# A change to a kernel

A Trainium2 kernel in Tile for eight cores. Each change is traced through the code before it is run; then its result is given, and at the end why.

## The inputs

From the reference program:

~~~python
kernel_name = 'mk_conv_preact_d2_conv_nchw128_485cb5'
~~~

The reference program's inputs, by name, type and shape, before any split over the cores:

~~~text
x: bfloat16 [16, 128, 128, 128]
L0_conv_w_in: bfloat16 [256, 128]
L0_conv_b_in: bfloat16 [256]
L0_conv_kg_w1: bfloat16 [256, 256]
L0_conv_kg_b1: bfloat16 [256]
L0_conv_kg_w2: bfloat16 [2304, 256]
L0_conv_kg_b2: bfloat16 [2304]
L0_conv_w_out: bfloat16 [128, 256]
L0_conv_b_out: bfloat16 [128]
L1_conv_freq_mask: bfloat16 [1, 128, 1, 1]
L1_conv_amp_w: bfloat16 [128, 128]
L1_conv_amp_b: bfloat16 [128]
L1_conv_phase_w: bfloat16 [128, 128]
L1_conv_phase_b: bfloat16 [128]
~~~

## The kernel

This version passes the check below. Parts that the changes do not touch are left out, as marked.

~~~python
import numpy as np
from concourse import mybir, bass
from concourse.libnrt import PhysicalAddress, get_dma_mask_from_physical
from concourse.replica_groups import logical_to_physical_core_id
BF = mybir.dt.bfloat16
F32 = mybir.dt.float32
AF = mybir.ActivationFunctionType
ALU = mybir.AluOpType
AX = mybir.AxisListType
ET = mybir.EngineType
NI, C, HID, NT = 16, 128, 256, 9
RPC, W = 16, 128
PX = RPC * W
NB, NU = 2, 12
GN_EPS = 1e-5
ALL8 = [list(range(8))]
BATCHES = [(0, 2), (2, 5), (5, 10), (10, 16)]
RING = 10
def input_shard_spec():
    return {}
def _constants():
    k = np.arange(128)
# ... lines 23 to 36 left out
                def val(h, w):
                    hh, ww = 16 * r + h + dy - 1, w + dx - 1
                    return 0.0 if (0 <= hh < 128 and 0 <= ww < 128) else -1.0
# ... lines 40 to 46 left out
def kernel(tc, ins, outs):
    nc = tc.nc
    ins = {k: v[tuple(slice(None) for _ in v.shape)] for k, v in ins.items()}
# ... lines 50 to 56 left out
    with ExitStack() as es:
        P = lambda name, bufs, **kw: es.enter_context(tc.tile_pool(name=name, bufs=bufs, **kw))
        cp = P("const", 1)
        wk = P("work", 2)
        sm = P("small", 2)
        pc = P("pc", 5, space=bass.MemoryType.PSUM)
        po = P("po", 2, space=bass.MemoryType.PSUM)
        ps = P("ps", 1, space=bass.MemoryType.PSUM)
        dp = P("dram", 1, space=bass.MemoryType.DRAM)
        def small(shape, dt, name, tag=None, bufs=None):
            kw = {} if bufs is None else {"bufs": bufs}
            return sm.tile(shape, dt, name=name, tag=tag or name, **kw)
        def psmall(name):
            return ps.tile([128, 512], F32, name=name, tag="ps")
        E_TOP, E_BOT = ((pid + 7) % 8) * RPC + RPC - 1, ((pid + 1) % 8) * RPC
        xt = {}
        def load_x(i, eng, halo=True):
            xt[i] = cp.tile([128, 18, W], BF, name=f"x{i}", tag="xr", bufs=RING)
            eng.dma_start(out=xt[i][:, 1:17, :], in_=x[i, :, bass.ds(pid * RPC, RPC), :])
            if halo:
                load_halo(i, eng)
        def load_halo(i, eng):
            eng.dma_start(out=xt[i][:, 0, :], in_=x[i, :, bass.ds(E_TOP, 1), :].rearrange("c h w -> c (h w)"))
            eng.dma_start(out=xt[i][:, 17, :], in_=x[i, :, bass.ds(E_BOT, 1), :].rearrange("c h w -> c (h w)"))
        def where(i):
            for bi, (a, b) in enumerate(BATCHES):
                if a <= i < b:
                    return bi, i - a
        lst = [small([128, b - a, 3], F32, f"lst{a}", tag=f"lst{a}", bufs=1) for a, b in BATCHES]
        def xflat(i):
            return xt[i][:, 1:17, :].rearrange("p h w -> p (h w)")
        def stat_sum(i):
            bi, j = where(i)
            junk = wk.tile([128, PX], BF, name=f"jk{i}", tag="e")[:] if i < 2 else xflat(i)
            nc.vector.tensor_scalar(out=junk, in0=xflat(i), scalar1=1.0, scalar2=0.0, op0=ALU.mult, op1=ALU.add, accum_out=lst[bi][:, j, 0:1])
            tick()
        def stat_sq(i, k, dve=False):
            bi, j = where(i)
            v = xflat(i)[:, k * 1024:(k + 1) * 1024]
            acc_ = lst[bi][:, j, 1 + k:2 + k]
            if dve:
                junk = wk.tile([128, PX], BF, name=f"jk{i}_{k}", tag="e")
                nc.vector.scalar_tensor_tensor(out=junk[:, 0:1024], in0=v, scalar=1.0, in1=v, op0=ALU.mult, op1=ALU.mult, accum_out=acc_)
            else:
                junk = wk.tile([128, 1024], BF, name=f"ja{i}_{k}", tag="jq", bufs=1)
                nc.scalar.activation(out=junk[:], in_=v, func=AF.Square, accum_out=acc_)
        batch_ev = {}
        def batch_exchange(bi):
            a, b = BATCHES[bi]
            n = b - a
            every = small([128, 8, n, 3], F32, f"ev_b{bi}", tag="ev", bufs=1)
            with tc.collective(replica_groups=ALL8, shared_outs=[every[:]], sems=1) as cc:
                cc.remote_dma_broadcast_einops(every[:].rearrange("p r n k -> p r (n k)"), lst[bi][:].rearrange("p n k -> p (n k)"), remote_sem=cc.sems[0], repeat="R p f -> S p R f")
                cc.wait_inc(cc.sems[0], 16, acquire=[every[:]])
            batch_ev[bi] = every
# ... lines 112 to 115 left out
        def defer(k, f):
            due.setdefault(clock[0] + k, []).append(f)
        def next_slot():
            clock[0] += 1
            for f in due.pop(clock[0], []):
                f()
        def tick():
            while chains:
                if next(chains[0], "end") != "end":
                    return
                chains.pop(0)
        def finish_chains():
            while chains:
                tick()
        def drain():
            while due:
                next_slot()
            finish_chains()
        def rsqrt_of_var(y, g0, g1, name, n):
            v = small([128, n, 1], F32, f"v_{name}", tag=f"v{n}")
            t = small([128, n, 1], F32, f"rt_{name}", tag=f"rt{n}")
            nc.vector.tensor_tensor(out=v[:], in0=g0, in1=g0, op=ALU.mult)
            yield
            nc.vector.tensor_tensor(out=v[:], in0=g1, in1=v[:], op=ALU.subtract)
            yield
            nc.vector.tensor_scalar(out=v[:], in0=v[:], scalar1=0.0, scalar2=GN_EPS, op0=ALU.max, op1=ALU.add)
            yield
            nc.vector.tensor_scalar(out=t[:].bitcast(I32), in0=v[:].bitcast(I32), scalar1=1, scalar2=None, op0=ALU.logical_shift_right)
            yield
            nc.vector.tensor_scalar(out=y[:].bitcast(I32), in0=t[:].bitcast(I32), scalar1=-1.0, scalar2=float(0x5F3759DF), op0=ALU.mult, op1=ALU.add)
            yield
            for _ in range(2):
                nc.vector.tensor_tensor(out=t[:], in0=y[:], in1=y[:], op=ALU.mult)
                yield
                nc.vector.scalar_tensor_tensor(out=t[:], in0=t[:], scalar=-0.5, in1=v[:], op0=ALU.mult, op1=ALU.mult)
                yield
                nc.vector.scalar_tensor_tensor(out=y[:], in0=t[:], scalar=1.5, in1=y[:], op0=ALU.add, op1=ALU.mult)
                yield
        man = es.enter_context(tc.manual_schedule(engines={ET.PE, ET.Activation, ET.DVE, ET.Pool, ET.SP}))
        load_x(0, nc.sync, halo=False)
        load_x(1, nc.sync, halo=False)
        base = cp.tile([128, 4, 128], F32, name="base")
        nc.scalar.dma_start(out=base[:], in_=base_d[:, :, :])
        win = wk.tile([128, 2, C], BF, name="win", tag="yb0")
        nc.scalar.dma_start(out=win[:], in_=ins["L0_conv_w_in"].rearrange("(h o) c -> o h c", h=2))
        w1 = wk.tile([128, 2, HID], BF, name="w1", tag="yb0")
        nc.scalar.dma_start(out=w1[:], in_=ins["L0_conv_kg_w1"].rearrange("(h o) c -> o h c", h=2))
        w2 = []
        for h in range(2):
            w2.append(wk.tile([128, NT, HID], BF, name=f"w2_{h}", tag="wt"))
            nc.sync.dma_start(out=w2[h][:], in_=ins["L0_conv_kg_w2"].rearrange("(h o t) j -> o h t j", h=2, t=NT)[:, h])
        vec = cp.tile([128, 8], BF, name="vec")
        for j, (nm, n) in enumerate([("L0_conv_b_in", 2), ("L0_conv_kg_b1", 2)]):
            nc.scalar.dma_start(out=vec[:, 2 * j:2 * j + 2], in_=ins[nm].rearrange("(h p) -> p h", h=2))
        binr = cp.tile([16, HID], BF, name="binr")
        nc.gpsimd.dma_start(out=binr[:], in_=ins["L0_conv_b_in"].rearrange("(a n) -> a n", a=1).broadcast_to((16, HID)))
        def load_b2(name, eng):
            t = small([16, 2304], BF, f"b2r_{name}", tag="bk", bufs=1)
            eng.dma_start(out=t[:], in_=ins["L0_conv_kg_b2"].rearrange("(a n) -> a n", a=1).broadcast_to((16, 2304)))
            return t
        b2r0 = load_b2("b0", nc.gpsimd)
        load_halo(0, nc.sync)
        border_f = wk.tile([128, 284], F32, name="border_f", tag="x1", bufs=3)
        nc.sync.dma_start(out=border_f[:], in_=border_d[bass.ds(pid, 1), :, :].rearrange("a p f -> p (a f)"))
        mask = cp.tile([128, 2], F32, name="mask")
        nc.sync.dma_start(out=mask[:], in_=mask_d[bass.ds(pid, 1), :, :].rearrange("a p f -> p (a f)"))
        for j, nm in enumerate(["L0_conv_b_out", "L1_conv_amp_b", "L1_conv_phase_b"]):
            nc.sync.dma_start(out=vec[:, 4 + j:5 + j], in_=ins[nm].rearrange("(p a) -> p a", a=1))
        nc.sync.dma_start(out=vec[:, 7:8], in_=ins["L1_conv_freq_mask"].rearrange("a c b d -> c (a b d)"))
        wout = wk.tile([128, 2, HID], BF, name="wout", tag="x1", bufs=3)
        nc.sync.dma_start(out=wout[:, 0, :], in_=ins["L0_conv_w_out"])
        nc.sync.dma_start(out=wout[:, 1, 0:128], in_=ins["L1_conv_amp_w"])
        nc.sync.dma_start(out=wout[:, 1, 128:256], in_=ins["L1_conv_phase_w"])
        ones = cp.tile([128, 128], BF, name="ones")
        nc.vector.memset(ones[:], 1.0)
        warm = small([128, 1], F32, "warm", bufs=1)
        nc.scalar.activation(out=warm[:], in_=ones[:, 0:1], func=AF.Mish)
        bkT = [cp.tile([128, HID], BF, name=f"bkT{j}") for j in range(3)]
        for j in range(3):
            nc.vector.memset(bkT[j][:], 0.0)
        identb = cp.tile([128, 128], BF, name="identb")
        nc.vector.tensor_copy(out=identb[:], in_=base[:, 3, :])
        def transpose_blocks(dst, blocks, name, eng):
            pt = pc.tile([128, 4, 128], BF, name=name, tag="pc")
            n = len(blocks)
            for j in range(n):
                nc.tensor.transpose(pt[:, j, :], blocks[j], identb[:])
            if eng is nc.scalar:
                nc.scalar.copy(out=dst, in_=pt[:, 0:n, :])
            else:
                nc.vector.tensor_copy(out=dst, in_=pt[:, 0:n, :])
        winT = cp.tile([128, 2, 128], BF, name="winT")
        winS = cp.tile([128, 2, HID], BF, name="winS")
        w1T = cp.tile([128, 4, 128], BF, name="w1T")
        w2T = cp.tile([128, 36, 128], BF, name="w2T")
        woutT = cp.tile([128, 2, 128], BF, name="woutT")
# ... lines 212 to 226 left out
        w2v = w2T[:].rearrange("p (h jh t) o -> p jh t h o", jh=2, t=NT)
        for k in range(2):
            nc.gpsimd.tensor_scalar(out=winS[:, k, :], in0=winT[:].rearrange("p h o -> p (h o)"), scalar1=1.0 - 0.5 * k, scalar2=None, op0=ALU.mult)
        vf = cp.tile([128, 8], F32, name="vf")
        nc.vector.tensor_copy(out=vf[:], in_=vec[:])
        border = cp.tile([128, 284], BF, name="border")
        nc.vector.tensor_copy(out=border[:], in_=border_f[:])
        s_all = cp.tile([128, NI], F32, name="s_all")
        kd = {bi: dp.tile([b - a, NU, HID], BF, name=f"kd{a}") for bi, (a, b) in enumerate(BATCHES) if bi}
        bkd = {bi: dp.tile([b - a, NT, HID], BF, name=f"bkd{a}") for bi, (a, b) in enumerate(BATCHES) if bi}
        bps = {}
        def hidden(bi):
            a, b = BATCHES[bi]
            n = b - a
            nm = f"b{bi}"
            every = batch_ev[bi]
            pg = psmall(f"pg_{nm}")
            nc.tensor.matmul(pg[:, 0:24 * n], lhsT=base[:, 2, :], rhs=every[:].rearrange("p r n k -> p (r n k)"), start=True, stop=True)
            red = small([128, n, 1], F32, f"red_{nm}", tag=f"red{n}")
            nc.vector.tensor_reduce(out=red[:, :, 0], in_=every[:, :, :, 0].rearrange("p r n -> p n r"), axis=AX.X, op=ALU.add)
            g = small([128, n, 3], F32, f"g_{nm}", tag=f"g{n}")
            nc.vector.tensor_reduce(out=g[:], in_=pg[:, 0:24 * n].rearrange("p (r n k) -> p n k r", r=8, k=3), axis=AX.X, op=ALU.add)
            nc.vector.tensor_tensor(out=g[:, :, 1:2], in0=g[:, :, 1:2], in1=g[:, :, 2:3], op=ALU.add)
            s = small([128, n, 1], F32, f"s_{nm}", tag=f"s{n}")
            if bi == 0:
                for _ in rsqrt_of_var(s, g[:, :, 0:1], g[:, :, 1:2], nm, n):
                    pass
            else:
                chains.append(rsqrt_of_var(s, g[:, :, 0:1], g[:, :, 1:2], nm, n))
                for _ in range(3):
                    yield
                finish_chains()
            zf = small([128, n, 1], F32, f"zf_{nm}", tag=f"zf{n}")
            nc.vector.scalar_tensor_tensor(out=zf[:], in0=red[:], scalar=1.0 / (8 * PX), in1=g[:, :, 0:1], op0=ALU.mult, op1=ALU.subtract)
            z = small([128, n, 1], BF, f"z_{nm}", tag=f"z{n}")
            nc.vector.tensor_tensor(out=z[:], in0=zf[:], in1=s[:], op=ALU.mult)
            yield
            pp = psmall(f"pp_{nm}")
            for h in range(2):
                nc.tensor.matmul(pp[:, h * n:(h + 1) * n], lhsT=winT[:, h, :], rhs=z[:, :, 0], start=True, stop=True)
            pooled = small([128, 2, n], BF, f"pl_{nm}", tag=f"pl{n}")
            for h in range(2):
                nc.vector.tensor_scalar(out=pooled[:, h, :], in0=pp[:, h * n:(h + 1) * n], scalar1=vf[:, h:h + 1], scalar2=None, op0=ALU.add)
            zm = small([128, n, 1], BF, f"zm_{nm}", tag=f"zm{n}")
            nc.vector.scalar_tensor_tensor(out=zm[:], in0=g[:, :, 0:1], scalar=-1.0, in1=s[:], op0=ALU.mult, op1=ALU.mult)
            nc.vector.tensor_copy(out=s_all[:, a:b], in_=s[:, :, 0])
            yield
            ph = psmall(f"ph_{nm}")
            for oh in range(2):
                for jh in range(2):
                    nc.tensor.matmul(ph[:, oh * n:(oh + 1) * n], lhsT=w1T[:, jh * 2 + oh, :], rhs=pooled[:, jh, :], start=(jh == 0), stop=(jh == 1))
            yield ph, zm
        def shifted_bias(bi, zm):
            n = BATCHES[bi][1] - BATCHES[bi][0]
            pb = psmall(f"pb_b{bi}")
            nc.tensor.matmul(pb[0:n, 0:HID], lhsT=zm[:, :, 0], rhs=winT[:].rearrange("p h o -> p (h o)"), start=True, stop=True)
            bp = small([16, HID], BF, f"bp_b{bi}", tag="bp", bufs=1)
            nc.vector.tensor_tensor(out=bp[0:n, :], in0=pb[0:n, 0:HID], in1=binr[0:n, :], op=ALU.add)
            bps[bi] = bp
        def batch(bi):
            a, b = BATCHES[bi]
            n = b - a
            nm = f"b{bi}"
            for r in hidden(bi):
                if r is None:
                    yield
            ph, zm = r
            hcx = small([128, 2, n], BF, f"hcx_{nm}", tag=f"hcx{n}")
            for h in range(2):
                nc.vector.tensor_scalar(out=hcx[:, h, :], in0=ph[:, h * n:(h + 1) * n], scalar1=vf[:, 2 + h:3 + h], scalar2=0.0, op0=ALU.add, op1=ALU.max)
            b2r = b2r0 if bi == 1 else load_b2(nm, nc.gpsimd)
            yield
            shifted_bias(bi, zm)
            yield
            ksb = small([16, NU, HID], BF, f"ksb_{nm}", tag="ksb", bufs=1)
            b2v = b2r[0:1, :].rearrange("p (o t) -> p t o", t=NT)
            for t0 in range(0, NT, 2):
                nt = min(2, NT - t0)
                pk = psmall(f"pk_{nm}_{t0}")
                nc.tensor.matmul(pk[0:n, 0:nt * HID], lhsT=ones[0:1, 0:n], rhs=b2v[:, t0:t0 + nt, :], start=True, stop=False)
                for jh in range(2):
                    nc.tensor.matmul(pk[0:n, 0:nt * HID], lhsT=hcx[:, jh, :], rhs=w2v[:, jh, t0:t0 + nt], start=False, stop=(jh == 1))
                o = t0 if t0 < 6 else t0 + 3
                nc.scalar.copy(out=ksb[0:n, o:o + nt, :], in_=pk[0:n, 0:nt * HID].rearrange("p (t o) -> p t o", t=nt))
                yield
            bk = small([16, NT, HID], BF, f"bk_{nm}", tag="bk", bufs=1)
            for q, o in enumerate((0, 3, 9)):
                nc.gpsimd.tensor_tensor(out=bk[0:n, 3 * q:3 * q + 3], in0=ksb[0:n, o:o + 3], in1=bps[bi][0:n, :].rearrange("p (a o) -> p a o", a=1).broadcast_to((n, 3, HID)), op=ALU.mult)
                yield
            nc.sync.dma_start(out=bkd[bi][:], in_=bk[0:n, :, :])
            for _ in winograd(ksb[0:n], nm):
                yield
            nc.sync.dma_start(out=kd[bi][:], in_=ksb[0:n])
            yield
        def winograd(k, nm):
            n = k.shape[0]
            e02 = small([128, 3, HID], BF, f"e02_{nm}", tag="e02", bufs=1)
            nc.vector.tensor_tensor(out=e02[0:n], in0=k[:, 0:3], in1=k[:, 9:12], op=ALU.add)
            yield
            nc.vector.tensor_tensor(out=k[:, 6:9], in0=e02[0:n], in1=k[:, 3:6], op=ALU.subtract)
            yield
            nc.vector.tensor_tensor(out=k[:, 3:6], in0=e02[0:n], in1=k[:, 3:6], op=ALU.add)
        kbs = {}
        b2d = b2r0[0:1, :].rearrange("p (o t) -> p t o", t=NT)
        def kernel_bias(pts, k, t0, nt):
            nc.tensor.matmul(pts[k][:, 0:nt * HID], lhsT=ones[0:1, :], rhs=b2d[:, t0:t0 + nt, :], start=True, stop=False)
        def direct(i, hb, pts=None, tap_engines="vvvvv"):
            kb = kbs[i] = wk.tile([128, NU, HID], BF, name=f"kb{i}", tag="kb", bufs=1)
            for k, t0 in enumerate(range(0, NT, 2)):
                nt = min(2, NT - t0)
                if pts is None:
                    pt = psmall(f"pk{i}_{t0}")
                    kernel_bias([pt], 0, t0, nt)
                else:
                    pt = pts[k]
                for jh in range(2):
                    nc.tensor.matmul(pt[:, 0:nt * HID], lhsT=hb[:, jh, :], rhs=w2v[:, jh, t0:t0 + nt], start=False, stop=(jh == 1))
                o = t0 if t0 < 6 else t0 + 3
                src = pt[:, 0:nt * HID].rearrange("p (t o) -> p t o", t=nt)
                if tap_engines[k] == "v":
                    nc.vector.tensor_copy(out=kb[:, o:o + nt], in_=src)
                else:
                    nc.scalar.copy(out=kb[:, o:o + nt], in_=src)
                yield
            bk = small([16, NT, HID], BF, f"bk{i}", tag="ksb", bufs=1)
            bpv = bps[0][0:2, :].rearrange("p (a o) -> p a o", a=1).broadcast_to((2, 3, HID))
            wg = winograd(kb[:], f"d{i}")
            eng = nc.gpsimd if i else nc.vector
            def shifted(o):
                eng.tensor_tensor(out=bk[0:2, min(o, 6):min(o, 6) + 3, :], in0=kb[0:2, o:o + 3], in1=bpv, op=ALU.mult)
            next(wg)
            shifted(3)
            if i:
                yield
            for _ in wg:
                if i:
                    yield
            if i == 0:
                part = weight_tensor(0)
            for o in (0, 9):
                shifted(o)
            nc.sync.dma_start(out=bkT[i][0:NT, :], in_=bk[i:i + 1, :, :])
            if i == 0:
                weight_part(0, *part, slice(128, 256))
            yield
        wts, biases = {}, {}
        def load_kernels(i):
            bi, j = where(i)
            kbs[i] = wk.tile([128, NU, HID], BF, name=f"kb{i}", tag="kb", bufs=1)
            nc.gpsimd.dma_start(out=kbs[i][:], in_=kd[bi][j:j + 1].broadcast_to((128, NU, HID)))
            nc.gpsimd.dma_start(out=bkT[i % 3][0:NT, :], in_=bkd[bi][j])
        def weight_tensor(i):
            kb = kbs[i]
            ws = wk.tile([128, 2, HID], BF, name=f"ws{i}", tag="ws")
            nc.vector.tensor_scalar(out=ws[:], in0=winS[:], scalar1=s_all[:, i:i + 1], scalar2=None, op0=ALU.mult)
            wt = wts[i] = wk.tile([128, NU, HID], BF, name=f"wt{i}", tag="wt")
            weight_part(i, kb, ws, slice(0, 128) if i == 0 else slice(0, 256))
            return kb, ws
        def weight_part(i, kb, ws, sl):
            eng = nc.vector if i in (0, 1, 2, 3, 5, 6, 10) else nc.gpsimd
            n = sl.stop - sl.start
            for k in range(2):
                v = lambda t: t[:, :, sl].rearrange("p (u x) o -> p u x o", x=3)[:, 1:3] if k == 0 else t[:, :, sl].rearrange("p (u x) o -> p u x o", x=3)[:, 0:4:3]
                eng.tensor_tensor(out=v(wts[i]), in0=v(kb), in1=ws[:, 1 - k, sl].rearrange("p (a b o) -> p a b o", a=1, b=1).broadcast_to((128, 2, 3, n)), op=ALU.mult)
            tick()
        def weight_bias(i):
            pbias = psmall(f"pbias{i}")
            for h in range(2):
                nc.tensor.matmul(pbias[:, h:h + 1], lhsT=bkT[i % 3][:, h * 128:(h + 1) * 128], rhs=ones[:, 0:1], start=True, stop=True)
            bias = biases[i] = small([128, 2], F32, f"bias{i}", tag="bias", bufs=4)
            nc.vector.tensor_copy(out=bias[:], in_=pbias[:, 0:2])
            tick()
        ds = {}
        def xform_tiles(i):
            if i not in ds:
                ds[i] = (wk.tile([128, 16, W], BF, name=f"e{i}", tag="e"), wk.tile([128, 2, 8, W], BF, name=f"d{i}", tag="d"))
        def xform_e(i, half):
            xform_tiles(i)
            if half == 0:
                nc.vector.tensor_scalar(out=xt[i][:, 0, :], in0=xt[i][:, 0, :], scalar1=mask[:, 0:1], scalar2=None, op0=ALU.mult)
            else:
                nc.vector.tensor_scalar(out=xt[i][:, 17, :], in0=xt[i][:, 17, :], scalar1=mask[:, 1:2], scalar2=None, op0=ALU.mult)
            a = 8 * half
            nc.vector.tensor_tensor(out=ds[i][0][:, a:a + 8, :], in0=xt[i][:, a:a + 8, :], in1=xt[i][:, a + 2:a + 10, :], op=ALU.subtract)
            tick()
        def xform_d(i, u, eng):
            xform_tiles(i)
            eng.tensor_tensor(out=ds[i][1][:, u], in0=xt[i][:, 2:17:2, :], in1=xt[i][:, 1:16:2, :], op=ALU.subtract if u else ALU.add)
        hs = {}
        pend = []
        def flush_mish():
            while pend:
                i, b, h, yb = pend.pop()
                nc.scalar.activation(out=yb[:], in_=yb[:], func=AF.Mish, bias=biases[i][:, h:h + 1], scale=1.0)
                hs[i, b, h] = yb
        def output_row(yb, u, pt, sd):
            if u == 0:
                nc.vector.tensor_tensor(out=yb[:, 0:8:2, :], in0=pt[:], in1=sd[u][:], op=ALU.add)
            else:
                nc.vector.tensor_tensor(out=yb[:, 1:8:2, :], in0=sd[u][:], in1=pt[:], op=ALU.subtract)
            tick()
        def conv(i, b, h, fill=()):
            wt, (de, d12) = wts[i], ds[i]
            rows = {0: de[:, 8 * b:8 * b + 8:2, :], 3: de[:, 8 * b + 1:8 * b + 8:2, :], 1: d12[:, 0, 4 * b:4 * b + 4, :], 2: d12[:, 1, 4 * b:4 * b + 4, :]}
            hsl = slice(h * 128, (h + 1) * 128)
            yb = wk.tile([128, 8, W], BF, name=f"yb{i}_{b}_{h}", tag=f"yb{h}")
            bkt = bkT[i % 3][:, hsl]
            m = {}
            for n, u in enumerate((1, 2, 0, 3)):
                next_slot()
                pt = pc.tile([128, 4, W], F32, name=f"pc{i}_{b}_{h}_{u}", tag="pc")
                last = 2 if u in (1, 2) else None
                for k, dx in enumerate((1, 0, 2)):
                    lo, hi = max(0, 1 - dx), W - max(0, dx - 1)
                    nc.tensor.matmul(pt[:, :, lo:hi], lhsT=wt[:, u * 3 + dx, hsl], rhs=rows[u][:, :, lo + dx - 1:hi + dx - 1], start=(k == 0), stop=(k == last))
                if u in (1, 2):
                    m[u] = wk.tile([128, 4, W], BF, name=f"m{i}_{b}_{h}_{u}", tag=f"m{u}")
                    nc.scalar.copy(out=m[u][:], in_=pt[:])
                else:
                    par = 0 if u == 0 else 1
                    if u == 0 and b == 0:
                        nc.tensor.matmul(pt[:, 0, 1:W - 1], lhsT=bkt, rhs=border[:, 32:158], start=False, stop=False)
                    if u == 3 and b == NB - 1:
                        nc.tensor.matmul(pt[:, 3, 1:W - 1], lhsT=bkt, rhs=border[:, 158:284], start=False, stop=False)
                    nc.tensor.matmul(pt[:, :, 0:W:W - 1], lhsT=bkt, rhs=border[:, b * 16 + par * 8:b * 16 + par * 8 + 8].rearrange("p (a b) -> p a b", a=4), start=False, stop=True)
                    defer(1, lambda u=u, pt=pt: output_row(yb, u, pt, sd))
                if u == 0:
                    flush_mish()
                    sd = {0: wk.tile([128, 4, W], BF, name=f"s{i}_{b}_{h}", tag="s"), 3: wk.tile([128, 4, W], BF, name=f"t{i}_{b}_{h}", tag="t")}
                    nc.vector.tensor_tensor(out=sd[0][:], in0=m[1][:], in1=m[2][:], op=ALU.add)
                    tick()
                    nc.vector.tensor_tensor(out=sd[3][:], in0=m[1][:], in1=m[2][:], op=ALU.subtract)
                    tick()
                for f in fill[n]:
                    f()
            pend.append((i, b, h, yb))
        x1s, acc = {}, {}
        def outproj(i, b, j):
            if b == 0 and j == 0:
                x1s[i] = wk.tile([128, PX], BF, name=f"x1_{i}", tag="x1", bufs=3)
                acc[i] = small([128, 2, 4], F32, f"acc{i}", tag="acc", bufs=4)
            q = 2 * b + j
            pt = po.tile([128, 512], F32, name=f"po{i}_{q}", tag="po")
# ... lines 470 to 472 left out
            def residual():
                nc.vector.scalar_tensor_tensor(out=x1, in0=pt[:], scalar=vf[:, 4:5], in1=xt[i][:, 1 + 4 * q:5 + 4 * q, :].rearrange("p a b -> p (a b)"), op0=ALU.add, op1=ALU.add, accum_out=acc[i][:, 0, q:q + 1])
                tick()
            def square():
                junk = wk.tile([128, 512], BF, name=f"jq{i}_{q}", tag="jq", bufs=1)
                nc.scalar.activation(out=junk[:], in_=x1, func=AF.Square, accum_out=acc[i][:, 1, q:q + 1])
# ... lines 479 to 482 left out
            def __init__(self, i):
                self.i = i
                self.every = small([128, 8, 2, 4], F32, f"evg{i}", tag="evg", bufs=3)
                self.cm = tc.collective(replica_groups=ALL8, shared_outs=[self.every[:]], sems=1)
                self.cc = self.cm.__enter__()
            def run(self):
                cc, i, every = self.cc, self.i, self.every
                cc.remote_dma_broadcast_einops(every[:].rearrange("p r k q -> p r (k q)"), acc[i][:].rearrange("p k q -> p (k q)"), remote_sem=cc.sems[0], repeat="R p f -> S p R f")
                cc.wait_inc(cc.sems[0], 16, acquire=[every[:]])
                evs[i] = every
                self.cm.__exit__(None, None, None)
        class Output:
            def __init__(self, j):
                self.j, self.np = j, 4
                self.rv = [wk.tile([128, 7, PX // 2], BF, name=f"rv{j}_{b}", tag="recv", bufs=3) for b in range(NB)]
                self.cm = tc.collective(replica_groups=ALL8, shared_outs=[t[:] for t in self.rv], sems=self.np, stream="out", alternate_barrier_sems=True)
                self.cc = self.cm.__enter__()
# ... lines 500 to 535 left out
        def prep1(i):
            chains.append(prep_chain(i))
        def prep2(i):
            finish_chains()
            m1, sm_ = l1[i]
            pb = psmall(f"pb1_{i}")
            nc.tensor.matmul(pb[:, 0:1], lhsT=mT[:], rhs=sm_[:], start=True, stop=True)
            b1 = small([128, 1], F32, f"b1_{i}", tag="b1", bufs=3)
            l1[i] = (m1, b1)
            nc.vector.tensor_tensor(out=b1[:], in0=c1[:], in1=pb[:, 0:1], op=ALU.subtract)
        def layer1(i, q):
            m1, b1 = l1[i]
            x1 = x1s[i][:, q * 512:(q + 1) * 512]
            pt = po.tile([128, 512], F32, name=f"pl{i}_{q}", tag="po")
            nc.tensor.matmul(pt[:], lhsT=m1[:], rhs=x1, start=True, stop=True)
            r = wk.tile([128, 512], BF, name=f"r{i}_{q}", tag="r", bufs=3)
            def add():
                nc.vector.tensor_tensor(out=x1, in0=r[:], in1=x1, op=ALU.add)
                tick()
            defer(1, lambda: nc.scalar.activation(out=r[:], in_=pt[:], func=AF.Relu, bias=b1[:], scale=1.0))
            defer(2, add)
        mT = cp.tile([128, 128], F32, name="mT")
        c1 = cp.tile([128, 1], F32, name="c1")
        def static_l1():
            fm = cp.tile([128, 1], F32, name="fm")
            nc.vector.tensor_scalar(out=fm[:], in0=vf[:, 7:8], scalar1=1.0 / 128, scalar2=None, op0=ALU.mult)
            awpf = wk.tile([128, 4, 128], F32, name="awpf", tag="x1", bufs=3)
            nc.scalar.copy(out=awpf[:, 0:2, :], in_=wout[:, 1, :].rearrange("p (a n) -> p a n", a=2))
            t1 = awpf[:, 2:4, :]
            transpose_blocks(woutT[:], [wout[:, 0, h * 128:(h + 1) * 128] for h in range(2)], "twout", nc.scalar)
            yield
            pm = psmall("pm1")
            for a in range(2):
                nc.tensor.matmul(pm[:, a * 128:(a + 1) * 128], lhsT=awpf[:, a, :], rhs=base[:, a, :], start=True, stop=True)
            nc.scalar.activation(out=t1.rearrange("p a n -> p (a n)"), in_=pm[:, 0:256], func=AF.Copy, scale=fm[:, 0:1])
            yield
            pm = psmall("pm2")
            for a in range(2):
                nc.tensor.matmul(pm[:, 0:128], lhsT=base[:, a, :], rhs=t1[:, a, :], start=(a == 0), stop=(a == 1))
            nc.scalar.copy(out=mT[:], in_=pm[:, 0:128])
            abpb = cp.tile([128, 2], F32, name="abpb")
            nc.vector.tensor_scalar(out=abpb[:, 0:1], in0=vf[:, 5:6], scalar1=1.0 / 128, scalar2=None, op0=ALU.mult)
            nc.vector.tensor_scalar(out=abpb[:, 1:2], in0=vf[:, 6:7], scalar1=-1.0 / 128, scalar2=None, op0=ALU.mult)
            yield
            pm = psmall("pm3")
            for a in range(2):
                nc.tensor.matmul(pm[:, 0:1], lhsT=base[:, a, :], rhs=abpb[:, a:a + 1], start=(a == 0), stop=(a == 1))
            nc.vector.tensor_copy(out=c1[:], in_=pm[:, 0:1])
            yield
        F = lambda f, *a: (lambda: f(*a))
        xform_d(0, 0, nc.gpsimd)
        xform_d(0, 1, nc.gpsimd)
        pts = [pc.tile([128, 512], F32, name=f"pk0_{k}", tag="pc") for k in range(5)]
        for k, t0 in enumerate(range(0, NT, 2)):
            kernel_bias(pts, k, t0, min(2, NT - t0))
        for i in range(2, 5):
            for k in range(2):
                stat_sq(i, k)
        for r in hidden(0):
            pass
        ph, zm = r
        hb = []
        for img in range(2):
            hb.append(cp.tile([128, 2, 128], BF, name=f"hb{img}"))
            for h in range(2):
                nc.vector.tensor_scalar(out=hb[img][:, h, :], in0=ph[:, 2 * h + img:2 * h + img + 1].broadcast_to((128, 128)), scalar1=vf[:, 2 + h:3 + h], scalar2=0.0, op0=ALU.add, op1=ALU.max)
        shifted_bias(0, zm)
        xform_e(0, 0)
        xform_e(0, 1)
        for i in range(2, 5):
            stat_sum(i)
        for _ in direct(0, hb[0], pts, "sssss"):
            pass
        gathers = {}
        def open_stats(i):
            gathers[i] = Gather(i)
        def exchange_stats(i):
            gathers[i].run()
        def send(i):
            Output(i).send(x1s[i])
        from collections import defaultdict
        plan = [defaultdict(list) for _ in range(NI)]
        def put(i, s, *fs):
            if i < NI:
                plan[i][s].extend(fs)
        def put_steps(i, s, make, n):
            box = []
            def step():
                if not box:
                    box.append(make())
                next(box[0], None)
            for k in range(n):
                put(i + (s + k) // 16, (s + k) % 16, step)
            return i + (s + n) // 16, (s + n) % 16
        def put_stat(i, s, j):
            put(i, s, F(stat_sum, j), F(stat_sq, j, 0))
            put(i, s + 1, F(stat_sq, j, 1))
        put(0, 0, F(batch_exchange, 1))
        put(0, 0, lambda: [load_x(j, nc.sync) for j in range(5, 8)])
        put(1, 0, lambda: [load_x(j, nc.sync) for j in range(8, 10)])
        put(0, 3, F(weight_bias, 0))
        put_steps(0, 2, lambda: direct(1, hb[1], None, "sssss"), 10)
        put_steps(0, 6, static_l1, 4)
        put(0, 12, F(weight_tensor, 1))
        put(0, 14, F(weight_bias, 1))
        li, ls = put_steps(0, 6, lambda: batch(1), 20)
        put(1, 10, F(load_kernels, 2))
        put(1, 15, F(weight_tensor, 2), F(weight_bias, 2), F(load_kernels, 3))
        put_stat(0, 14, 5)
        put_stat(1, 2, 6)
        put_stat(1, 6, 7)
        put_stat(1, 13, 8)
        put_stat(2, 2, 9)
        put_steps(3, 0, lambda: batch(2), 20)
        put(4, 4, F(load_kernels, 5))
        put_stat(4, 2, 10)
        put_stat(4, 10, 11)
        put_stat(5, 2, 12)
        put_stat(5, 10, 13)
        put_stat(6, 2, 14)
        put_stat(7, 2, 15)
        put_steps(8, 0, lambda: batch(3), 20)
        put(9, 4, F(load_kernels, 10))
        for i in range(NI):
            p = i - 1
            if i > 0:
                put(i, 4, F(outproj, p, 1, 0))
                put(i, 5, F(outproj, p, 1, 1))
            if i > 1:
                put(i, 6, F(prep2, i - 2))
                for k, s in enumerate((8, 9, 10, 11)):
                    put(i, s, F(layer1, i - 2, k))
            if i > 0:
                put(i, 8, F(exchange_stats, p))
                i > 1 and put(i, 14, F(send, i - 2))
                put(i, 13 if i < NI - 1 else 11, F(prep1, p))
            if i == 2:
                put(i, 8, F(batch_exchange, 2))
            if i == 7:
                put(i, 8, F(batch_exchange, 3))
            if i + 1 < NI:
                put(i, 0 if i < 2 else 8, F(xform_d, i + 1, 0, nc.gpsimd), F(xform_d, i + 1, 1, nc.gpsimd))
                put(i, 10, F(xform_e, i + 1, 0))
                put(i, 13, F(xform_e, i + 1, 1))
            put(i, 14, F(open_stats, i))
            put(i, 12, F(outproj, i, 0, 0))
            put(i, 13, F(outproj, i, 0, 1))
            if 1 <= i and i + 9 < NI:
                put(i, 13, F(load_x, i + 9, nc.sync))
            if i in (2, 4, 5, 9):
                put(i, 13 if i in (4, 9) else 5, F(weight_tensor, i + 1))
                put(i, 14 if i in (4, 9) else 6, F(weight_bias, i + 1))
            elif 2 <= i < NI - 1:
                put(i, 0, F(weight_tensor, i + 1))
                put(i, 1, F(weight_bias, i + 1))
            if 1 < i and i + 2 < NI and i not in (3, 8):
                put(i, 14 if i in (4, 9) else 8, F(load_kernels, i + 2))
        for i in range(NI):
            for k, (b, h) in enumerate(((0, 0), (0, 1), (1, 0), (1, 1))):
                conv(i, b, h, [plan[i][4 * k + n] for n in range(4)])
        p = NI - 1
        next_slot()
        prep2(p - 1)
# ... lines 699 to 722 left out
~~~

## The check

Each version is built for the chip and then run in the instruction-level simulator with its race detector on. The run must end, and the outputs must be finite and agree with the reference within bounds. A version can fail by a data race, a semaphore race, a deadlock, NaN or inf, wrong values, a read of memory that it has not written, or a refusal by the build. The simulator fills memory that was never written with NaN and refuses most reads of bytes that still belong to an earlier tile. Tile gives a tile its slot at its first write; tiles of one tag take their slots in the order in which the code first writes them, while other ready work may be reordered; a deadlock over slots is found when the kernel is built.

## Change 1, to the kernel above

~~~diff
--- before.py
+++ after.py
@@ -156,7 +156,7 @@
         load_x(1, nc.sync, halo=False)
         base = cp.tile([128, 4, 128], F32, name="base")
         nc.scalar.dma_start(out=base[:], in_=base_d[:, :, :])
-        win = wk.tile([128, 2, C], BF, name="win", tag="yb0")
+        win = cp.tile([128, 2, C], BF, name="win")
         nc.scalar.dma_start(out=win[:], in_=ins["L0_conv_w_in"].rearrange("(h o) c -> o h c", h=2))
         w1 = wk.tile([128, 2, HID], BF, name="w1", tag="yb0")
         nc.scalar.dma_start(out=w1[:], in_=ins["L0_conv_kg_w1"].rearrange("(h o) c -> o h c", h=2))
@@ -167,13 +167,8 @@
         vec = cp.tile([128, 8], BF, name="vec")
         for j, (nm, n) in enumerate([("L0_conv_b_in", 2), ("L0_conv_kg_b1", 2)]):
             nc.scalar.dma_start(out=vec[:, 2 * j:2 * j + 2], in_=ins[nm].rearrange("(h p) -> p h", h=2))
-        binr = cp.tile([16, HID], BF, name="binr")
-        nc.gpsimd.dma_start(out=binr[:], in_=ins["L0_conv_b_in"].rearrange("(a n) -> a n", a=1).broadcast_to((16, HID)))
-        def load_b2(name, eng):
-            t = small([16, 2304], BF, f"b2r_{name}", tag="bk", bufs=1)
-            eng.dma_start(out=t[:], in_=ins["L0_conv_kg_b2"].rearrange("(a n) -> a n", a=1).broadcast_to((16, 2304)))
-            return t
-        b2r0 = load_b2("b0", nc.gpsimd)
+        b2o = cp.tile([128, 2, NT], BF, name="b2o")
+        nc.gpsimd.dma_start(out=b2o[:], in_=ins["L0_conv_kg_b2"].rearrange("(h o t) -> o h t", h=2, t=NT))
         load_halo(0, nc.sync)
         border_f = wk.tile([128, 284], F32, name="border_f", tag="x1", bufs=3)
         nc.sync.dma_start(out=border_f[:], in_=border_d[bass.ds(pid, 1), :, :].rearrange("a p f -> p (a f)"))
@@ -276,14 +271,8 @@
                 for jh in range(2):
                     nc.tensor.matmul(ph[:, oh * n:(oh + 1) * n], lhsT=w1T[:, jh * 2 + oh, :], rhs=pooled[:, jh, :], start=(jh == 0), stop=(jh == 1))
             yield ph, zm
-        def shifted_bias(bi, zm):
-            n = BATCHES[bi][1] - BATCHES[bi][0]
-            pb = psmall(f"pb_b{bi}")
-            nc.tensor.matmul(pb[0:n, 0:HID], lhsT=zm[:, :, 0], rhs=winT[:].rearrange("p h o -> p (h o)"), start=True, stop=True)
-            bp = small([16, HID], BF, f"bp_b{bi}", tag="bp", bufs=1)
-            nc.vector.tensor_tensor(out=bp[0:n, :], in0=pb[0:n, 0:HID], in1=binr[0:n, :], op=ALU.add)
-            bps[bi] = bp
-        def batch(bi):
+        kernels = {}
+        def generate(bi):
             a, b = BATCHES[bi]
             n = b - a
             nm = f"b{bi}"
@@ -294,85 +283,89 @@
             hcx = small([128, 2, n], BF, f"hcx_{nm}", tag=f"hcx{n}")
             for h in range(2):
                 nc.vector.tensor_scalar(out=hcx[:, h, :], in0=ph[:, h * n:(h + 1) * n], scalar1=vf[:, 2 + h:3 + h], scalar2=0.0, op0=ALU.add, op1=ALU.max)
-            b2r = b2r0 if bi == 1 else load_b2(nm, nc.gpsimd)
-            yield
-            shifted_bias(bi, zm)
-            yield
-            ksb = small([16, NU, HID], BF, f"ksb_{nm}", tag="ksb", bufs=1)
-            b2v = b2r[0:1, :].rearrange("p (o t) -> p t o", t=NT)
-            for t0 in range(0, NT, 2):
-                nt = min(2, NT - t0)
-                pk = psmall(f"pk_{nm}_{t0}")
-                nc.tensor.matmul(pk[0:n, 0:nt * HID], lhsT=ones[0:1, 0:n], rhs=b2v[:, t0:t0 + nt, :], start=True, stop=False)
-                for jh in range(2):
-                    nc.tensor.matmul(pk[0:n, 0:nt * HID], lhsT=hcx[:, jh, :], rhs=w2v[:, jh, t0:t0 + nt], start=False, stop=(jh == 1))
-                o = t0 if t0 < 6 else t0 + 3
-                nc.scalar.copy(out=ksb[0:n, o:o + nt, :], in_=pk[0:n, 0:nt * HID].rearrange("p (t o) -> p t o", t=nt))
-                yield
-            bk = small([16, NT, HID], BF, f"bk_{nm}", tag="bk", bufs=1)
-            for q, o in enumerate((0, 3, 9)):
-                nc.gpsimd.tensor_tensor(out=bk[0:n, 3 * q:3 * q + 3], in0=ksb[0:n, o:o + 3], in1=bps[bi][0:n, :].rearrange("p (a o) -> p a o", a=1).broadcast_to((n, 3, HID)), op=ALU.mult)
-                yield
-            nc.sync.dma_start(out=bkd[bi][:], in_=bk[0:n, :, :])
-            for _ in winograd(ksb[0:n], nm):
-                yield
-            nc.sync.dma_start(out=kd[bi][:], in_=ksb[0:n])
-            yield
-        def winograd(k, nm):
-            n = k.shape[0]
-            e02 = small([128, 3, HID], BF, f"e02_{nm}", tag="e02", bufs=1)
-            nc.vector.tensor_tensor(out=e02[0:n], in0=k[:, 0:3], in1=k[:, 9:12], op=ALU.add)
-            yield
-            nc.vector.tensor_tensor(out=k[:, 6:9], in0=e02[0:n], in1=k[:, 3:6], op=ALU.subtract)
-            yield
-            nc.vector.tensor_tensor(out=k[:, 3:6], in0=e02[0:n], in1=k[:, 3:6], op=ALU.add)
+            yield
+            pk = psmall(f"pk_{nm}")
+            for h in range(2):
+                nc.tensor.matmul(pk[:, (18 + h) * n:(19 + h) * n], lhsT=winT[:, h, :], rhs=zm[:, :, 0], start=True, stop=True)
+            for t in range(NT):
+                for h in range(2):
+                    for jh in range(2):
+                        nc.tensor.matmul(pk[:, (2 * t + h) * n:(2 * t + h + 1) * n], lhsT=w2T[:, (h * 2 + jh) * NT + t, :], rhs=hcx[:, jh, :], start=(jh == 0), stop=(jh == 1))
+            kk = small([128, n, NT, 2], BF, f"kk_{nm}", tag="kk", bufs=1)
+            nc.vector.tensor_tensor(out=kk[:], in0=pk[:, 0:18 * n].rearrange("p (t h n) -> p n t h", t=NT, h=2), in1=b2o[:].rearrange("p (a h) t -> p a t h", a=1).broadcast_to((128, n, NT, 2)), op=ALU.add)
+            bp = small([128, n, 2], F32, f"bp_{nm}", tag="bp", bufs=1)
+            nc.vector.tensor_tensor(out=bp[:], in0=pk[:, 18 * n:20 * n].rearrange("p (h n) -> p n h", h=2), in1=vf[:, 0:2].rearrange("p (a h) -> p a h", a=1).broadcast_to((128, n, 2)), op=ALU.add)
+            kw = small([128, n, NU, 2], BF, f"kw_{nm}", tag="kw", bufs=1)
+            e02 = small([128, n, 3, 2], BF, f"e02_{nm}", tag="e02", bufs=1)
+            nc.vector.tensor_tensor(out=e02[:], in0=kk[:, :, 0:3], in1=kk[:, :, 6:9], op=ALU.add)
+            nc.vector.tensor_copy(out=kw[:, :, 0:3], in_=kk[:, :, 0:3])
+            nc.vector.tensor_tensor(out=kw[:, :, 3:6], in0=e02[:], in1=kk[:, :, 3:6], op=ALU.add)
+            nc.vector.tensor_tensor(out=kw[:, :, 6:9], in0=e02[:], in1=kk[:, :, 3:6], op=ALU.subtract)
+            nc.vector.tensor_copy(out=kw[:, :, 9:12], in_=kk[:, :, 6:9])
+            kernels[bi] = kk, bp, kw
+            yield
+        def kernel_biases(bi):
+            kk, bp, _ = kernels[bi]
+            n = kk.shape[1]
+            bk = small([128, n, NT, 2], BF, f"bk_b{bi}", tag="bk", bufs=1)
+            nc.vector.tensor_tensor(out=bk[:], in0=kk[:], in1=bp[:].rearrange("p n (a h) -> p n a h", a=1).broadcast_to((128, n, NT, 2)), op=ALU.mult)
+            return bk
+        def batch(bi):
+            a, b = BATCHES[bi]
+            n = b - a
+            yield from generate(bi)
+            kw = kernels[bi][2]
+            bk = kernel_biases(bi)
+            yield
+            m = n // 2 if n > 5 else n
+            blocks = [kw[:, k:k + m].rearrange("p n u h -> p (n u h)") for k in range(0, n, m)] + [bk[:].rearrange("p n t h -> p (n t h)")]
+            pt = ps.tile([128, 3, 128], BF, name=f"ptk_b{bi}", tag="ps")
+            sb = small([128, 3, 128], BF, f"ksb_b{bi}", tag="ksb", bufs=1)
+            for k, blk in enumerate(blocks):
+                w = blk.shape[1]
+                nc.tensor.transpose(pt[0:w, k, :], blk, identb[:])
+                nc.scalar.copy(out=sb[0:w, k, :], in_=pt[0:w, k, :])
+            for k in range(len(blocks) - 1):
+                nc.sync.dma_start(out=kd[bi][k * m:(k + 1) * m].rearrange("n u (h o) -> (n u h) o", h=2), in_=sb[0:24 * m, k, :])
+            nc.sync.dma_start(out=bkd[bi][:].rearrange("n t (h o) -> (n t h) o", h=2), in_=sb[0:18 * n, len(blocks) - 1, :])
+            yield
+        def direct_biases():
+            bk = kernel_biases(0)
+            pt = ps.tile([128, 3, 128], BF, name="ptk_b0", tag="ps")
+            sb = small([128, 3, 128], BF, "ksb_b0", tag="ksb", bufs=1)
+            for i in range(2):
+                nc.tensor.transpose(pt[0:18, i, :], bk[:, i].rearrange("p t h -> p (t h)"), identb[:])
+                nc.scalar.copy(out=sb[0:18, i, :], in_=pt[0:18, i, :])
+                nc.sync.dma_start(out=bkT[i][0:NT, :].rearrange("t (h o) -> t h o", h=2), in_=sb[0:18, i, :])
+        def direct(i, eng, evac):
+            kw = kernels[0][2]
+            dg = wk.tile([128, 2, NU, 128], BF, name=f"dg{i}", tag="kb", bufs=2)
+            wt = wts[i] = wk.tile([128, NU, HID], BF, name=f"wt{i}", tag="wt")
+            sh = small([128, 2], F32, f"sh{i}", tag="sh")
+            nc.vector.tensor_copy(out=sh[:, 0:1], in_=s_all[:, i:i + 1])
+            nc.vector.tensor_scalar(out=sh[:, 1:2], in0=s_all[:, i:i + 1], scalar1=0.5, scalar2=None, op0=ALU.mult)
+            for h in range(2):
+                for u in (1, 2, 0, 3):
+                    ku = kw[:, i, 3 * u:3 * u + 3, h:h + 1].broadcast_to((128, 3, 128))
+                    eng.tensor_tensor(out=dg[:, h, 3 * u:3 * u + 3, :], in0=identb[:].rearrange("p (a o) -> p a o", a=1).broadcast_to((128, 3, 128)), in1=ku, op=ALU.mult)
+            yield
+            for h in range(2):
+                for q, u in enumerate((1, 2, 0, 3)):
+                    pt = (pc if i == 0 else po).tile([128, 512], F32, name=f"pw{i}_{h}_{u}", tag="pc" if i == 0 else "po")
+                    nc.tensor.matmul(pt[:, 0:384], lhsT=win[:, h, :], rhs=dg[:, h, 3 * u:3 * u + 3, :].rearrange("p u o -> p (u o)"), start=True, stop=True)
+                    o = wt[:, 3 * u:3 * u + 3, h * 128:(h + 1) * 128]
+                    src = pt[:, 0:384].rearrange("p (u o) -> p u o", u=3)
+                    sc = sh[:, 1:2] if u in (1, 2) else sh[:, 0:1]
+                    if evac[q] == "v":
+                        nc.vector.tensor_scalar(out=o, in0=src, scalar1=sc, scalar2=None, op0=ALU.mult)
+                    else:
+                        nc.scalar.activation(out=o, in_=src, func=AF.Copy, scale=sc)
+                    yield
         kbs = {}
-        b2d = b2r0[0:1, :].rearrange("p (o t) -> p t o", t=NT)
-        def kernel_bias(pts, k, t0, nt):
-            nc.tensor.matmul(pts[k][:, 0:nt * HID], lhsT=ones[0:1, :], rhs=b2d[:, t0:t0 + nt, :], start=True, stop=False)
-        def direct(i, hb, pts=None, tap_engines="vvvvv"):
-            kb = kbs[i] = wk.tile([128, NU, HID], BF, name=f"kb{i}", tag="kb", bufs=1)
-            for k, t0 in enumerate(range(0, NT, 2)):
-                nt = min(2, NT - t0)
-                if pts is None:
-                    pt = psmall(f"pk{i}_{t0}")
-                    kernel_bias([pt], 0, t0, nt)
-                else:
-                    pt = pts[k]
-                for jh in range(2):
-                    nc.tensor.matmul(pt[:, 0:nt * HID], lhsT=hb[:, jh, :], rhs=w2v[:, jh, t0:t0 + nt], start=False, stop=(jh == 1))
-                o = t0 if t0 < 6 else t0 + 3
-                src = pt[:, 0:nt * HID].rearrange("p (t o) -> p t o", t=nt)
-                if tap_engines[k] == "v":
-                    nc.vector.tensor_copy(out=kb[:, o:o + nt], in_=src)
-                else:
-                    nc.scalar.copy(out=kb[:, o:o + nt], in_=src)
-                yield
-            bk = small([16, NT, HID], BF, f"bk{i}", tag="ksb", bufs=1)
-            bpv = bps[0][0:2, :].rearrange("p (a o) -> p a o", a=1).broadcast_to((2, 3, HID))
-            wg = winograd(kb[:], f"d{i}")
-            eng = nc.gpsimd if i else nc.vector
-            def shifted(o):
-                eng.tensor_tensor(out=bk[0:2, min(o, 6):min(o, 6) + 3, :], in0=kb[0:2, o:o + 3], in1=bpv, op=ALU.mult)
-            next(wg)
-            shifted(3)
-            if i:
-                yield
-            for _ in wg:
-                if i:
-                    yield
-            if i == 0:
-                part = weight_tensor(0)
-            for o in (0, 9):
-                shifted(o)
-            nc.sync.dma_start(out=bkT[i][0:NT, :], in_=bk[i:i + 1, :, :])
-            if i == 0:
-                weight_part(0, *part, slice(128, 256))
-            yield
         wts, biases = {}, {}
         def load_kernels(i):
             bi, j = where(i)
-            kbs[i] = wk.tile([128, NU, HID], BF, name=f"kb{i}", tag="kb", bufs=1)
+            kbs[i] = wk.tile([128, NU, HID], BF, name=f"kb{i}", tag="kb", bufs=2)
             nc.gpsimd.dma_start(out=kbs[i][:], in_=kd[bi][j:j + 1].broadcast_to((128, NU, HID)))
             nc.gpsimd.dma_start(out=bkT[i % 3][0:NT, :], in_=bkd[bi][j])
         def weight_tensor(i):
@@ -380,15 +373,9 @@
             ws = wk.tile([128, 2, HID], BF, name=f"ws{i}", tag="ws")
             nc.vector.tensor_scalar(out=ws[:], in0=winS[:], scalar1=s_all[:, i:i + 1], scalar2=None, op0=ALU.mult)
             wt = wts[i] = wk.tile([128, NU, HID], BF, name=f"wt{i}", tag="wt")
-            weight_part(i, kb, ws, slice(0, 128) if i == 0 else slice(0, 256))
-            return kb, ws
-        def weight_part(i, kb, ws, sl):
-            eng = nc.vector if i in (0, 1, 2, 3, 5, 6, 10) else nc.gpsimd
-            n = sl.stop - sl.start
             for k in range(2):
-                v = lambda t: t[:, :, sl].rearrange("p (u x) o -> p u x o", x=3)[:, 1:3] if k == 0 else t[:, :, sl].rearrange("p (u x) o -> p u x o", x=3)[:, 0:4:3]
-                eng.tensor_tensor(out=v(wts[i]), in0=v(kb), in1=ws[:, 1 - k, sl].rearrange("p (a b o) -> p a b o", a=1, b=1).broadcast_to((128, 2, 3, n)), op=ALU.mult)
-            tick()
+                v = lambda t: t[:].rearrange("p (u x) o -> p u x o", x=3)[:, 1:3] if k == 0 else t[:].rearrange("p (u x) o -> p u x o", x=3)[:, 0:4:3]
+                nc.gpsimd.tensor_tensor(out=v(wt), in0=v(kb), in1=ws[:, 1 - k, :].rearrange("p (a b o) -> p a b o", a=1, b=1).broadcast_to((128, 2, 3, HID)), op=ALU.mult)
         def weight_bias(i):
             pbias = psmall(f"pbias{i}")
             for h in range(2):
@@ -585,27 +572,18 @@
         F = lambda f, *a: (lambda: f(*a))
         xform_d(0, 0, nc.gpsimd)
         xform_d(0, 1, nc.gpsimd)
-        pts = [pc.tile([128, 512], F32, name=f"pk0_{k}", tag="pc") for k in range(5)]
-        for k, t0 in enumerate(range(0, NT, 2)):
-            kernel_bias(pts, k, t0, min(2, NT - t0))
         for i in range(2, 5):
             for k in range(2):
                 stat_sq(i, k)
-        for r in hidden(0):
+        for _ in generate(0):
             pass
-        ph, zm = r
-        hb = []
-        for img in range(2):
-            hb.append(cp.tile([128, 2, 128], BF, name=f"hb{img}"))
-            for h in range(2):
-                nc.vector.tensor_scalar(out=hb[img][:, h, :], in0=ph[:, 2 * h + img:2 * h + img + 1].broadcast_to((128, 128)), scalar1=vf[:, 2 + h:3 + h], scalar2=0.0, op0=ALU.add, op1=ALU.max)
-        shifted_bias(0, zm)
+        for _ in direct(0, nc.vector, "vsvs"):
+            pass
+        direct_biases()
         xform_e(0, 0)
         xform_e(0, 1)
         for i in range(2, 5):
             stat_sum(i)
-        for _ in direct(0, hb[0], pts, "sssss"):
-            pass
         gathers = {}
         def open_stats(i):
             gathers[i] = Gather(i)
@@ -634,28 +612,27 @@
         put(0, 0, lambda: [load_x(j, nc.sync) for j in range(5, 8)])
         put(1, 0, lambda: [load_x(j, nc.sync) for j in range(8, 10)])
         put(0, 3, F(weight_bias, 0))
-        put_steps(0, 2, lambda: direct(1, hb[1], None, "sssss"), 10)
-        put_steps(0, 6, static_l1, 4)
-        put(0, 12, F(weight_tensor, 1))
+        d1 = direct(1, nc.gpsimd, "ssss")
+        put(0, 1, lambda: next(d1))
+        for k in range(8):
+            put(0, 6 + k, lambda: next(d1))
+        put_steps(0, 3, static_l1, 4)
+        put_steps(0, 6, lambda: batch(1), 12)
         put(0, 14, F(weight_bias, 1))
-        li, ls = put_steps(0, 6, lambda: batch(1), 20)
-        put(1, 10, F(load_kernels, 2))
-        put(1, 15, F(weight_tensor, 2), F(weight_bias, 2), F(load_kernels, 3))
+        put(1, 6, F(load_kernels, 2))
         put_stat(0, 14, 5)
         put_stat(1, 2, 6)
         put_stat(1, 6, 7)
         put_stat(1, 13, 8)
         put_stat(2, 2, 9)
-        put_steps(3, 0, lambda: batch(2), 20)
-        put(4, 4, F(load_kernels, 5))
+        put_steps(2, 13, lambda: batch(2), 12)
         put_stat(4, 2, 10)
         put_stat(4, 10, 11)
         put_stat(5, 2, 12)
         put_stat(5, 10, 13)
         put_stat(6, 2, 14)
         put_stat(7, 2, 15)
-        put_steps(8, 0, lambda: batch(3), 20)
-        put(9, 4, F(load_kernels, 10))
+        put_steps(7, 13, lambda: batch(3), 12)
         for i in range(NI):
             p = i - 1
             if i > 0:
@@ -682,14 +659,11 @@
             put(i, 13, F(outproj, i, 0, 1))
             if 1 <= i and i + 9 < NI:
                 put(i, 13, F(load_x, i + 9, nc.sync))
-            if i in (2, 4, 5, 9):
-                put(i, 13 if i in (4, 9) else 5, F(weight_tensor, i + 1))
-                put(i, 14 if i in (4, 9) else 6, F(weight_bias, i + 1))
-            elif 2 <= i < NI - 1:
-                put(i, 0, F(weight_tensor, i + 1))
-                put(i, 1, F(weight_bias, i + 1))
-            if 1 < i and i + 2 < NI and i not in (3, 8):
-                put(i, 14 if i in (4, 9) else 8, F(load_kernels, i + 2))
+            if 1 <= i < NI - 1:
+                put(i, 10 if i == 1 else 0, F(weight_tensor, i + 1))
+                put(i, 11 if i == 1 else 1, F(weight_bias, i + 1))
+            if i > 0 and i + 2 < NI:
+                put(i, 12, F(load_kernels, i + 2))
         for i in range(NI):
             for k, (b, h) in enumerate(((0, 0), (0, 1), (1, 0), (1, 1))):
                 conv(i, b, h, [plan[i][4 * k + n] for n in range(4)])
~~~

### Trace

1. Hunks in order. (a) `win` moves from tag `yb0` to the const pool. (b) `binr`, `load_b2` and `b2r0` go; `b2o` [128,2,9] arrives by a gpsimd DMA. (c) `shifted_bias` goes; `generate` builds `kk`, `bp`, `kw` with outputs on partitions, using one `ps` bank. (d) `batch` transposes `kw` and `bk` into a bf16 `ps` tile, copies to `sb` (tag `ksb`), and DMAs to `kd`/`bkd`. (e) `direct_biases` is new; `direct` builds diagonals `dg` (tag `kb`, now 2 slots) and multiplies by `win` into `pc` or `po` tiles. (f) `weight_tensor` uses gpsimd only; `weight_part` goes. (g) The preamble drops `pts` and `hb`. (h) The plan: `d1`, `static_l1`, the batches, loads and weights move.

2. Do removed names survive? `b2r0`, `binr`, `hb`, `pts` and `shifted_bias` have no printed readers left. `bps` stays as an empty dict. `win` keeps its name and its scalar-queue load, so readers in lines 212-226 (left out) still find it. `yb0` now holds `w1` and then the `yb` tiles, in two slots. Space: the second `kb` slot adds 6144 bytes and `win` 512, while `bk` falls from 4608 to 216, `ksb` from 6144 to 768 and `e02` from 1536 to 72; the total falls.

3. Is the generated kernel the same number? Formerly `w2v` was `p (h jh t) o`; the new index `(h * 2 + jh) * NT + t` picks the same block. With lhsT [j,o] and `hcx[:, jh, :]` [j,n], column `(2t+h)*n` gets output o of half h, tap t. `b2o` splits b2 as `(h o t)`, the old `(o t)`. The maximum column is 20·6 = 120 of 512. `kw` gives `e02+k1` at 3:6, `e02-k1` at 6:9, raw taps at 0:3 and 9:12, as the old winograd did. The values agree.

4. Twenty column groups share a `pk` bank, each with `start=True`. Does one clear another's partial sum? The Trainium skill's PSUM page says a first matmul clears bits over the bank, not data. Each jh pair starts and stops before the next pair begins, so no open group is disturbed and finished columns keep their data.

5. Operand rules: the `kk` add has one PSUM input, `pk`, and one SBUF input, `b2o`, with three free dimensions; the existing weight product also has three. gpsimd in `direct(1)` touches only `identb`, `kw` and `dg`; PSUM evacuation there is "ssss". Transposes write bf16 to bf16, 128 elements per row, and ACT only reads that bank. These are legal.

6. Transposed sizes: n=3 gives 72 and 54 rows; n=5 gives 120 and 90; n=6 gives m=3, rows 72, 72 and 108, three blocks in `[128, 3, 128]`. Row order `(n u h)` matches the `kd` view `(n u h) o`, and `(n t h)` matches `bkd`. For images 0 and 1, 18 rows `(t h)` go to `bkT[i][0:NT, :]` seen as `t h o`: the destination is (9,2,128) and the source (18,128). Elements run in the same order and dim 0 alone carries partitions. Whether the builder takes unequal shapes is not stated; the removed DMA paired (9,256) with (1,9,256), so exact equality is not demanded. This leaves a small residue.

7. `direct` arithmetic: lhsT `win[:, h, :]` is [o,c], `dg` is diag(k) for three taps, so the product is win[o,c]·k[o] at [c,(u,o)], 384 fp32, 1536 bytes in one bank. Scale is `sh[:, 1:2]` = 0.5·s for u in (1,2), else s; the old view put `ws[:,1]`, half weight, on u 1:3. Same.

8. Generator counts: `direct` yields 1 + 8 = 9; `next(d1)` is called at slot 1 and slots 6 to 13, nine times, so no StopIteration. `wt1` is complete at (0,13), before conv(1). `batch` yields 3+1+1 in `hidden`, two in `generate` and two more: nine, under the 12 steps.

9. Are `kd` loads early? batch(1): steps (0,6) to (0,14); load 2 at (1,6). batch(2): (2,13) to (3,5), after `batch_exchange(2)` at (2,8) and its last statistic at (2,3); load 5 at (3,12). batch(3): (7,13) to (8,5); load 10 at (8,12). Every write precedes its read in program order, so Tile sees the dependency.

10. Slot reuse. `kb`: dg0, dg1, kb2 (1,6), kb3 (1,12), kb4 (2,12); dg0's readers end in the preamble, dg1's at (0,13), kb2's at (1,10). `wt`: wt2 at (1,10) takes wt0's slot after conv(0); wt3 at (2,0) takes wt1's after conv(1). `bkT`: load 3 at (1,12) overwrites `bkT[0]` after conv(0); load 15 at (13,12) overwrites it after conv(12). One-slot `kw`: `kw_b1` is written at (0,12), after `dg1` read `kw_b0` at (0,1). No reader lies after its successor.

11. `ps` has one slot. `ph` leaves `hidden` by a yield, but `generate` passes only None on, so `hcx` reads `ph` before any other fill. `pk`, `pt` and static_l1's `pm` are each used up within one step.

12. `po` now mixes `pw1` tiles with outproj at slots 12 and 13: pw, po0, pw, po1 in two slots. po1 may take po0's slot, which is free only once the residual of po0 has read it. `next_slot()` at slot 13 runs before that fill; a one-slot deferral, the form `layer1` uses, closes it. Outproj's defer lines are left out, so this remains a point of doubt rather than a finding.

13. static_l1 at slots 3 to 6: `twout` is one extra `pc` tile; the tile five allocations back has had its reader emitted by then. `awpf` is the third `x1` tile, and x1s[0] at slot 12 follows `border_f`'s last read.

14. Dropped `tick()` calls only slow the chains; `finish_chains` in `prep2` and `hidden` still completes them. At (3,0) it may also finish prep_chain(1), whose `exchange_stats(1)` ran at (2,8), so no wait precedes its producer. gpsimd's weight products wait only on `ws` and the loaded `kb`.

15. Weighing: no certain fault was met. The riskiest new access is the `wt`/`kb` rotation with earlier loads, closed by `put(i, 12, F(load_kernels, i + 2))` falling after the weight products. The residues are the (18,128) to (9,2,128) DMA and the `po` interleave. The forecast is a pass.

Verdict before the run: it passes the check (chance of passing: 77 in 100).

### Result

The version passed the check.

## Why change 1 passed

A near version deadlocked:

~~~text
concourse.bass_interp.DeadlockException: Deadlock detected!
Tile pbias1_748 (needed by I-749, InstMatmult from kernel.py::384) is waiting for a slot of tag 'ps' of pool 'ps' (bufs=1); all of that tag's slots are held by pk_b1_676.
If the tiles on a line above must be live at the same time, raise bufs= for their tag or give some of them another tag.
Core 0, ins I-750, InstMatmult from kernel.py::384 deadlocked waiting for instruction I-749, InstMatmult from kernel.py::384 to start in instruction I-750
Core 0, ins I-752, InstTensorCopy from kernel.py::386 deadlocked waiting for instruction I-750, InstMatmult from kernel.py::384 to complete in instruction I-752
[cut]
~~~

From that version to this one:

~~~diff
--- before.py
+++ after.py
@@ -292,6 +292,4 @@
                     for jh in range(2):
                         nc.tensor.matmul(pk[:, (2 * t + h) * n:(2 * t + h + 1) * n], lhsT=w2T[:, (h * 2 + jh) * NT + t, :], rhs=hcx[:, jh, :], start=(jh == 0), stop=(jh == 1))
-                if t % 3 == 2:
-                    yield
             kk = small([128, n, NT, 2], BF, f"kk_{nm}", tag="kk", bufs=1)
             nc.vector.tensor_tensor(out=kk[:], in0=pk[:, 0:18 * n].rearrange("p (t h n) -> p n t h", t=NT, h=2), in1=b2o[:].rearrange("p (a h) t -> p a t h", a=1).broadcast_to((128, n, NT, 2)), op=ALU.add)
@@ -620,5 +618,5 @@
             put(0, 6 + k, lambda: next(d1))
         put_steps(0, 3, static_l1, 4)
-        put_steps(0, 6, lambda: batch(1), 15)
+        put_steps(0, 6, lambda: batch(1), 12)
         put(0, 14, F(weight_bias, 1))
         put(1, 6, F(load_kernels, 2))
@@ -628,5 +626,5 @@
         put_stat(1, 13, 8)
         put_stat(2, 2, 9)
-        put_steps(2, 13, lambda: batch(2), 15)
+        put_steps(2, 13, lambda: batch(2), 12)
         put_stat(4, 2, 10)
         put_stat(4, 10, 11)
@@ -635,5 +633,5 @@
         put_stat(6, 2, 14)
         put_stat(7, 2, 15)
-        put_steps(7, 13, lambda: batch(3), 15)
+        put_steps(7, 13, lambda: batch(3), 12)
         for i in range(NI):
             p = i - 1
~~~

The place most easily broken is the single `ps` slot: `ps = P("ps", 1, space=bass.MemoryType.PSUM)`, with every user on tag `ps`. In `generate`, `pk` is filled by 38 matmuls and released only after its last readers, the `kk` and `bp` adds. No yield now stands between `pk = psmall(f"pk_{nm}")` and those adds.

batch(1) gives five None yields in `hidden`, one after `hcx`, then one after `kernels[bi] = kk, bp, kw`. Starting at (0,6), its seventh step, at (0,12), therefore allocates, fills and empties `pk_b1`. The transposes of `ptk_b1` and their copies fall in one step at (0,14). `weight_bias(1)`, put later into that slot, follows them.

The near version had `if t % 3 == 2:` with a yield. It allocated `pk_b1` at (0,12), finished filling it at (0,14), and left the `kk` add to (0,15). `put(0, 14, F(weight_bias, 1))` then asked for `pbias1`: the message says it waits for a slot of tag `ps` "held by pk_b1_676". The bias copy I-752 waits on I-750, which waits on I-749. The cut part is likely the `kk` add queued behind that copy on VectorE, since `manual_schedule` names DVE. The one-slot rule comes from the message and the code.

On a chip. No chip run of this version is shown, and a pass in the simulator leaves that open.

The trace in hindsight. The forecast was right. Step 11 decided it: one `ps` slot, and `pk`, `pt` and `pm` "each used up within one step". Step 8's nine batch yields recount correctly. Step 14 is false in "gpsimd's weight products wait only on `ws` and the loaded `kb`": they also wait for the earlier readers of the `wt` slot, as step 10's own rotation implies. Step 1 is false in "`weight_tensor` uses gpsimd only": only its products do, while `ws` is still made by `nc.vector.tensor_scalar`. Step 15 is false in calling the `wt`/`kb` rotation the riskiest; the near version shows that `ps` was. The pass settles, in the simulator, step 6's doubt over the (18,128) to (9,2,128) DMA and step 12's doubt over `po`, which rested on left-out outproj lines.

To carry over. When generator steps are interleaved in a fixed slot plan, check that no yield separates the fill of a one-slot PSUM tile from its last read, and list which other users of that tag run in the gap.
